# A change to a kernel

A Trainium2 kernel in Tile. Each change is traced through the code before it is run; then its result is given, and at the end why.

## The inputs

The reference program's inputs, by name, type and shape:

~~~text
x: float32 [2, 256, 256]
ctx_1024: float32 [2, 4096, 256]
mask_1x1xSxS2_if1: int32 [1, 1, 256, 4096]
mask_SxS2_ff0: float32 [256, 4096]
L0_xattn_Wq: float32 [256, 256]
L0_xattn_bq: float32 [256]
L0_xattn_Wk: float32 [256, 256]
L0_xattn_bk: float32 [256]
L0_xattn_Wv: float32 [256, 256]
L0_xattn_bv: float32 [256]
L0_xattn_Wo: float32 [256, 256]
L0_xattn_bo: float32 [256]
L0_attn_norm_w: float32 [256]
L0_attn_in_w: float32 [1024, 256]
L0_attn_in_b: float32 [1024]
L0_attn_dwa_k: float32 [512, 1, 4]
L0_attn_dwa_b: float32 [512]
L0_attn_A: float32 [512, 16]
L0_attn_Bm: float32 [16, 512]
L0_attn_sym_k: float32 [512, 1, 9]
L0_attn_sym_b: float32 [512]
L0_attn_pw_w: float32 [512, 512]
L0_attn_pw_b: float32 [512]
L0_attn_ha_w: float32 [256, 512]
L0_attn_ha_b: float32 [256]
L0_attn_hb_w: float32 [256, 512]
L0_attn_hb_b: float32 [256]
L0_attn_fuse_w: float32 [512, 512]
L0_attn_fuse_b: float32 [512]
L0_attn_out_w: float32 [256, 512]
L0_attn_out_b: float32 [256]
L0_ffn_ln1_g: float32 [256]
L0_ffn_ln1_b: float32 [256]
L0_ffn_w1: float32 [1024, 256]
L0_ffn_b1: float32 [1024]
L0_ffn_ln2_g: float32 [1024]
L0_ffn_ln2_b: float32 [1024]
L0_ffn_w2: float32 [256, 1024]
L0_ffn_b2: float32 [256]
L1_xattn_Wq: float32 [256, 256]
L1_xattn_bq: float32 [256]
L1_xattn_Wk: float32 [256, 256]
L1_xattn_bk: float32 [256]
L1_xattn_Wv: float32 [256, 256]
L1_xattn_bv: float32 [256]
L1_attn_Wq: float32 [256, 1024]
L1_attn_Wk: float32 [256, 1024]
L1_attn_Wv: float32 [256, 1024]
L1_attn_Wo: float32 [1024, 256]
L1_ffn_expert_embeddings: float32 [8, 256]
L1_ffn_first_linear: float32 [8, 512, 256]
L1_ffn_second_linear: float32 [8, 256, 512]
~~~

## The kernel

This version passes the check below. Parts that the changes do not touch are left out, as marked.

~~~python
from contextlib import ExitStack
import numpy as np
import concourse.bass as bass
import concourse.tile as tile
from concourse import mybir
from concourse.masks import make_identity
from concourse._compat import with_exitstack
F32 = mybir.dt.float32
F32R = mybir.dt.float32r
BF16 = mybir.dt.bfloat16
I32 = mybir.dt.int32
AF = mybir.ActivationFunctionType
ALU = mybir.AluOpType
AX = mybir.AxisListType
P = 128
B = 2
S = 256
NTOK = B * S
NT = NTOK // P
D = 256
S2 = 4096
# ... lines 22 to 30 stand in the diff
        for g in list(live):
            try:
                next(g)
            except StopIteration:
                live.remove(g)
class Kernel:
    def __init__(self, tc, T, out, ctx):
        self.tc, self.nc, self.T, self.out, self.ctx = tc, tc.nc, T, out, ctx
        nc = self.nc
        self.pers = ctx.enter_context(tc.tile_pool(name="pers", bufs=1))
        self.sm = ctx.enter_context(tc.tile_pool(name="sm", bufs=4))
        pers = self.pers
# ... lines 43 to 49 stand in the diff
        nc.vector.tensor_copy(self.identb, self.ident)
        self.ones = pers.tile([P, P], F32, name="ones")
        nc.gpsimd.memset(self.ones, 1.0)
        self.nhalf = pers.tile([P, NT], F32, name="nhalf")
        nc.gpsimd.memset(self.nhalf, -0.5)
        self.round = pers.tile([P, 1], F32, name="round")
        nc.gpsimd.memset(self.round, ROUND)
        self.mv = pers.tile([P, NT, 2], F32, name="mvx")
        self.rs = pers.tile([P, NT, 2], F32, name="rsx")
        self.flip = 0
    def open_psum(self, ones, twos, accs=0):
        es = ExitStack()
        self.ps1, self.ps2, self.ps3 = (
            es.enter_context(self.tc.tile_pool(name=f"{n}{ones}", bufs=k, space=bass.MemoryType.PSUM)) if k else None
            for n, k in (("ps1", ones), ("ps2", twos), ("ps3", accs))
        )
        return es
    def bank(self, name):
        return self.ps1.tile([P, 512], F32, name=name, tag="ps1")
    def bank2(self, name):
        return self.ps2.tile([P, 2, 512], F32, name=name, tag="ps2")
    def evac(self, out, in_):
        self.flip ^= 1
        if self.flip:
            self.nc.vector.tensor_copy(out, in_)
        else:
            self.nc.scalar.copy(out, in_)
    def bcast_load(self, dst, src):
        n = src.shape[0]
        self.nc.sync.dma_start(dst, src.rearrange("(o n) -> o n", o=1).to_broadcast([P, n]))
    def rstd(self, out, var, eps):
        nc = self.nc
        n = var.shape[1]
        ve = self.sm.tile([P, NT], F32, name="ve", tag="ve")
        nc.vector.tensor_scalar(ve[:, :n], var, eps, None, ALU.add)
        nc.gpsimd.tensor_tensor(out, ve[:, :n], self.nhalf[:, :n], ALU.pow)
    def stats(self, t):
        st = self.sm.tile([P, 6], F32, name="bst", tag="bst")
        self.nc.vector.bn_stats(st, self.x[:, t, :])
        self.nc.vector.bn_aggr(self.mv[:, t, :], st)
    def layernorm(self, dst, src, eps=1e-5):
        nc = self.nc
        mv = self.sm.tile([P, NT, 2], F32, name="mv", tag="mv")
        for t in range(NT):
            st = self.sm.tile([P, 6], F32, name="bst", tag="bst")
            nc.vector.bn_stats(st, src[:, t, :])
            nc.vector.bn_aggr(mv[:, t, :], st)
        rs = self.sm.tile([P, NT], F32, name="rs", tag="rs")
        self.rstd(rs, mv[:, :, 1], eps)
        for t in range(NT):
            nc.vector.tensor_scalar(
                dst[:, t, :], src[:, t, :], mv[:, t, 0:1], rs[:, t : t + 1], ALU.subtract, ALU.mult
            )
    def to_T(self, dst, src, scale=None):
        nc = self.nc
        for c in range(2):
            ps = self.bank("psT")
            for t in range(NT):
                nc.tensor.transpose(ps[:, t * P : (t + 1) * P], src[:, t, c * P : (c + 1) * P], self.ident)
            if scale is None:
                self.evac(dst[:, c, :], ps)
            else:
                nc.vector.tensor_scalar(dst[:, c, :], ps, scale[:, c : c + 1], None, ALU.mult)
    def project_T(self, w, m, rhs, nk, emit, width=NTOK):
        for i in range(m):
            ps = self.bank("psP")
            for k in range(nk):
                self.nc.tensor.matmul(ps[:, :width], lhsT=w(k, i), rhs=rhs[:, k, :], start=k == 0, stop=k == nk - 1)
            emit(i, ps[:, :width])
    def l0_xattn(self):
        nc, T, tc = self.nc, self.T, self.tc
        H, HD, VD, NJ = 16, 16, 17, 8
        NP = H // 2
        es = ExitStack()
        self.keep = ExitStack()
        lk = self.lk = self.keep.enter_context(tc.tile_pool(name="lk", bufs=1))
        a1 = es.enter_context(tc.tile_pool(name="a1", bufs=1))
# ... lines 127 to 130 left out
        bias = a1.tile([P, 4], F32, name="bqk0")
# ... lines 132 to 144 left out
            return lk.tile([P, 2, n], F32, name="part", tag="part", bufs=2)
# ... lines 146 to 152 left out
        def project_k(b, f, j, ct):
# ... lines 154 to 160 left out
            part = part_tile(512, b + f == 0)
# ... lines 162 to 209 left out
        for j in range(NJ):
# ... lines 211 to 213 left out
            if j == 2:
                for f in range(2):
# ... lines 216 to 222 left out
                    part = part_tile(NTOK, True)
# ... lines 224 to 245 left out
        wo = lk.tile([P, 2, D], F32, name="wo")
        bo = a1.tile([P, D], F32, name="bo")
        sel = lk.tile([P, VD], F32, name="sel")
# ... lines 249 to 257 left out
        parts = [a1.tile([P, 2, 4, 32], BF16, name=f"parts{i}") for i in range(2)]
# ... lines 259 to 284 left out
        def project_v(b, j, ct):
# ... lines 286 to 290 left out
            for a in range(2):
                ps = self.bank("psV").rearrange("p (r e) -> p r e", r=2)
                for i in range(2):
                    for k in range(2):
                        n0 = (2 * a + i) * P
# ... lines 296 to 305 left out
        def take_max(u, mx, msh):
            nm = self.sm.tile([P, 4], F32, name="nm0", tag="nm0")
            nc.vector.tensor_reduce(nm, mx, AX.X, ALU.max, negate=True)
            sp = parts[u % 2]
            eng = nc.vector if u == NU - 1 else nc.gpsimd
            for i in range(3):
# ... lines 312 to 315 left out
                if i < 2:
# ... lines 317 to 320 left out
                    nm = rest
# ... lines 322 to 347 left out
        def weights_part(qz, kst, msh, par, j, p, sts, on_vector):
            nc.tensor.matmul(
                sts[0], lhsT=self.identb, rhs=addT[:, j].rearrange("p a q -> p (a q)"), start=True, stop=False,
                skip_group_check=True,
# ... lines 352 to 376 left out
        def weigh(av, vf, p, hp, par, j):
            for h in range(2):
                for a in range(2):
                    c = 32 * (2 * h + a)
                    o = ((2 * h + a) * H + 2 * hp + par) * VD
                    nc.tensor.matmul(
                        av[c : c + 32, :], lhsT=vf[:, o : o + 32], rhs=p[:, h, a, :],
                        start=j == 0 and par == 0, stop=j == NJ - 1, tile_position=(0, c), skip_group_check=True,
                    )
# ... lines 386 to 463 left out
        NU = B * NP
        mx, msh, avs, vf, cxo, pt = {}, {}, {}, {}, {}, {}
# ... lines 466 to 513 left out
        for _ in range(8):
# ... lines 515 to 576 left out
        self.ring = self.ctx.enter_context(self.tc.tile_pool(name="ring", bufs=24, side="right"))
    def slot(self, name, shape):
        n = int(np.prod(shape))
        assert n <= 1024
        t = self.ring.tile([P, 1024], F32, name=name, tag="w")[:, :n]
        if len(shape) == 2:
            t = t.rearrange("p (a b) -> p a b", a=shape[0])
        elif len(shape) == 3:
            t = t.rearrange("p (a b c) -> p a b c", a=shape[0], b=shape[1])
        return t
    def load(self, src):
        t = self.slot("w", src.shape[1:])
        self.nc.sync.dma_start(t, src)
        return t
# ... lines 591 to 601 left out
        rs = self.rs[:, t0 : t0 + 2, :]
# ... lines 603 to 613 left out
        ps = self.bank("psT").rearrange("p (c s) -> p c s", c=2)
# ... lines 615 to 623 left out
        nc, T, lk, cw = self.nc, self.T, self.lk, self.cw
# ... lines 625 to 656 left out
        def first():
            for _ in range(12):
                yield
            big = lk.tile([P, 4160], F32, name="big", tag="madd")
            PAD = self.PAD
            n = 4 * B * (S + 2 * PAD)
            val = F["val"] = big[:, 0:n].rearrange("p (c b s) -> p c b s", c=4, b=B)
            F["gate"] = big[:, n:].rearrange("p (c b s) -> p c b s", c=4, b=B)
            self.nc.gpsimd.memset(val[:, :, :, 0:PAD], 0.0)
            self.nc.gpsimd.memset(val[:, :, :, PAD + S :], 0.0)
            yield from self.bring_in(0, "val")
            for n, _ in enumerate(self.second_conv(0)):
                yield
                if n % 3 == 2:
                    yield
# ... lines 672 to 675 left out
    def bring_in(self, b, part, pairs=False):
# ... lines 677 to 718 left out
    def quantize_weight(self, n, w, q, parts=1):
# ... lines 720 to 727 left out
        ps = self.bank("psW")
# ... lines 729 to 747 left out
    def l0_rest(self, slow):
        nc, T, tc, F = self.nc, self.T, self.tc, self.F
        es = ExitStack()
        b1 = es.enter_context(tc.tile_pool(name="b1", bufs=1))
        b2 = es.enter_context(tc.tile_pool(name="b2", bufs=2))
# ... lines 753 to 767 left out
        row = b1.tile([P, 3, D], F32, name="rows")
        for i, n in enumerate(("g1", "be1", "b2")):
            self.bcast_load(row[:, i, :], T["f0_" + n])
        w2 = [self.load(T["f0_w2"][:, 4 * k : 4 * k + 4]) for k in range(2)]
# ... lines 772 to 828 left out
        def residual(b):
            for t in range(2 * b, 2 * b + 2):
                r = self.rs[:, t, 0:1]
                nm = b2.tile([P, 2], F32, name="nmr", tag="nmr", bufs=4)
# ... lines 833 to 841 left out
        def fuse_first(b):
            yps[b] = self.quads(self.bank2("psY"))
            for i in range(4):
                nc.tensor.matmul(
                    yps[b][:, i, :], lhsT=fab[:, i * P : (i + 1) * P], rhs=a16[b], start=i % 2 == 0, stop=False,
                    skip_group_check=True,
# ... lines 848 to 913 left out
        def ffn(t):
# ... lines 915 to 918 left out
            rs = b2.tile([P, 1], F32, name="rsf", tag="rsf", bufs=4)
# ... lines 920 to 930 left out
            psT = self.ps1.tile([P, 2, P], BF16, name="psTb", tag="ps1")
            for k in range(2):
                nc.tensor.transpose(psT[:, k, :], qa[:, k * P : (k + 1) * P], self.identb)
            qT = b2.tile([P, 2, P], BF16, name="qTb", tag="qTb")
# ... lines 935 to 951 left out
            st = b2.tile([P, 2, 6], F32, name="bst2", tag="bst2", bufs=4)
            for n in range(2):
                nc.vector.bn_stats(st[:, n, :], h2[:, n * 512 : (n + 1) * 512])
            mv = b2.tile([P, 2], F32, name="mv2", tag="mv2", bufs=4)
            nc.vector.bn_aggr(mv, st)
            rs = b2.tile([P, 1], F32, name="rs2", tag="rs2", bufs=4)
# ... lines 958 to 967 left out
            psT = self.ps1.tile([P, 8, P], BF16, name="psTb2", tag="ps1")
# ... lines 969 to 992 left out
        live = chain(slow[-1], self.bring_in(1, "val"))
        for n, _ in enumerate(live):
# ... lines 995 to 1005 left out
        def second():
            for _ in self.second_conv(1):
                yield
            while 1 not in yps:
                yield
            yield from heads(1)
        ternary = self.quantize_weight(2, w2, self.cst[:, 0:1024].bitcast(BF16))
        later = second()
# ... lines 1014 to 1016 left out
    def l1_xattn(self):
        nc, T, tc = self.nc, self.T, self.tc
        es = ExitStack()
        c1 = es.enter_context(tc.tile_pool(name="c1", bufs=1))
        c2 = es.enter_context(tc.tile_pool(name="c2", bufs=2))
# ... lines 1022 to 1034 left out
        qk = c1.tile([P, 2, NTOK], F32, name="qk")
# ... lines 1036 to 1039 left out
        ps = self.bank("psB")
# ... lines 1041 to 1051 left out
        def scores(t, ctxT, mask, res):
            sc = c2.tile([P, S2], F32, name="sc", tag="sc")
            for kb in range(8):
                ps = self.bank2("psS1")[:, 0, :]
                for k in range(2):
                    nc.tensor.matmul(
                        ps, lhsT=qk[:, k, t * P : (t + 1) * P], rhs=ctxT[kb][:, k, :], start=k == 0, stop=k == 1
                    )
                nc.vector.scalar_tensor_tensor(
                    sc[:, kb * 512 : (kb + 1) * 512], ps, sb[:, t : t + 1],
                    mask[kb // 2][:, (kb % 2) * 512 : (kb % 2 + 1) * 512], ALU.add, ALU.add,
                )
                yield
            nm = self.sm.tile([P, 1], F32, name="nm1", tag="nm1")
            nc.vector.tensor_reduce(nm, sc, AX.X, ALU.max, negate=True)
            su = self.sm.tile([P, 1], F32, name="su1", tag="su1")
            nc.scalar.activation(sc, sc, AF.Exp, bias=nm, accum_out=su)
            rc = self.sm.tile([P, 1], F32, name="rc1", tag="rc1")
            nc.vector.reciprocal(rc, su)
            res.append((sc, rc))
        def weigh(t, sc, rc, cn):
            av = self.bank("av1")[:, :D]
            def add(i, pT):
                for c in range(4):
                    nc.tensor.matmul(
                        av, lhsT=pT[:, c, :], rhs=cn[i][:, c, :], start=i + c == 0, stop=i == 7 and c == 3
                    )
            before = None
            for i in range(8):
                ps = self.bank2("psT1")[:, 0, :]
                for c in range(4):
                    nc.tensor.transpose(
                        ps[:, c * P : (c + 1) * P], sc[:, (4 * i + c) * P : (4 * i + c + 1) * P], self.ident
                    )
                pT = c2.tile([P, 4, P], F32, name="pT", tag="pT", bufs=3)
                self.evac(pT.rearrange("p a b -> p (a b)"), ps)
                if before is not None:
                    add(*before)
                before = (i, pT)
                yield
            add(*before)
            u = c2.tile([P, D], F32, name="u", tag="u")
            nc.vector.tensor_scalar(u, av, rc, None, ALU.mult)
            ps = self.bank2("psU")[:, 0, 0:D]
            for k in range(2):
                nc.tensor.transpose(ps[:, k * P : (k + 1) * P], u[:, k * P : (k + 1) * P], self.ident)
            uT = c2.tile([P, 2, P], F32, name="uT", tag="uT")
            nc.vector.tensor_copy(uT.rearrange("p a b -> p (a b)"), ps)
            ps = self.bank2("psO1")[:, 0, 0:D]
# ... lines 1101 to 1103 left out
            nc.vector.tensor_tensor(self.x[:, t, :], self.x[:, t, :], ps, ALU.add)
        masks, res, last = [], [], []
        for b in range(B):
            ctxT = [self.load(T["ctxT"][b, :, :, kb * 512 : (kb + 1) * 512]) for kb in range(8)]
            if b == 0:
                masks.append(get_mask(0))
            cn = [self.load(T["ctx"][b, :, 4 * i : 4 * i + 4, :]) for i in range(8)]
            if b == 0:
                masks.append(get_mask(1))
            for qc in range(2):
                t = 2 * b + qc
                interleave(scores(t, ctxT, masks[qc], res), *last)
                last = [weigh(t, *res[t], cn)]
        interleave(*last)
        es.close()
    def l1_attn(self):
# ... lines 1120 to 1360 stand in the diff
    k = Kernel(tc, T, out, ctx)
# ... lines 1362 to 1388 stand in the diff
    return a.reshape(-1, P, *a.shape[1:]).swapaxes(0, 1)
def layout(i):
    t = {"x": i["x"], "cst": constants()}
    ctx = i["ctx_1024"]
    t["ctxT"] = ctx.transpose(0, 2, 1).reshape(B, 2, P, S2).swapaxes(1, 2)
    t["ctx"] = ctx.reshape(B, NKC, P, D).swapaxes(1, 2)
    m = i["mask_1x1xSxS2_if1"].reshape(S, S2)
    t["x0_mask"] = m
    t["x0_maskT"] = m.T.reshape(8, 4, P, S).transpose(2, 0, 1, 3)
    t["x0_wq"] = chunks(i["L0_xattn_Wq"].T)
    t["x0_wkv"] = np.stack([chunks(i[f"L0_xattn_W{n}"].T) for n in "kv"], axis=1)
    p = np.arange(P)
    t["x0_b"] = np.concatenate([chunks(i[f"L0_xattn_b{n}"]) for n in "qk"], axis=1)
    t["x0_sel"] = (p[:, None] % 32 == np.arange(17)[None, :]).astype(np.float32)
    t["x0_wo"] = chunks(i["L0_xattn_Wo"].T)
    t["x0_bv"], t["x0_bo"] = i["L0_xattn_bv"], i["L0_xattn_bo"]
    a = {k[8:]: v for k, v in i.items() if k.startswith("L0_attn_")}
    t["a0_in"] = chunks(a["in_w"].T)
    t["a0_A"] = np.concatenate([chunks(a["A"]), np.zeros((P, 4, 16), np.float32)], axis=2)
    bm = np.concatenate([a["Bm"], np.zeros((16, 512), np.float32)])
    t["a0_BmT"] = chunks(np.concatenate([bm] * 4).T)
    t["a0_pwn"] = chunks(a["pw_w"])
    t["a0_hbn"], t["a0_fun"] = chunks(a["hb_w"]), chunks(a["fuse_w"][:, :256])
    t["a0_pw_b"], t["a0_ha_b"] = a["pw_b"], a["ha_b"]
    for n in ("ha", "hb", "fuse", "out"):
        t[f"a0_{n}"] = chunks(a[n + "_w"].T)
    t["a0_out_b"] = a["out_b"]
    cols = [chunks(a[n]) for n in ("norm_w", "in_b", "dwa_b", "sym_b", "pw_b", "fuse_b", "ha_b", "hb_b")]
    cols += [chunks(a["dwa_k"][:, 0]).reshape(P, 16), chunks(a["sym_k"][:, 0]).reshape(P, 36)]
    small = np.zeros((P, 88), np.float32)
    cols = np.concatenate(cols, axis=1)
    small[:, : cols.shape[1]] = cols
    t["a0_small"] = small
    f = {k[7:]: v for k, v in i.items() if k.startswith("L0_ffn_")}
    t["f0_w1"], t["f0_w2"] = chunks(f["w1"].T), chunks(f["w2"].T)
    t["f0_g1"], t["f0_be1"], t["f0_g2"], t["f0_be2"] = f["ln1_g"], f["ln1_b"], f["ln2_g"], f["ln2_b"]
    t["f0_b1"], t["f0_b2"] = f["b1"], f["b2"]
    t["x1_wqk"] = np.concatenate([chunks(i["L1_xattn_Wq"].T), chunks(i["L1_xattn_Wk"])], axis=1)
    t["x1_wv"] = chunks(i["L1_xattn_Wv"].T)
# ... lines 1428 to 1435 stand in the diff
    t["m_w2"] = i["L1_ffn_second_linear"].transpose(2, 0, 1).reshape(4, P, 8, D).transpose(1, 2, 0, 3)
    return {k: np.ascontiguousarray(v) for k, v in t.items()}
def kernel(**inputs):
    import concourse.bacc as bacc
    from concourse.bass_utils import run_bass_kernel_spmd
    nc = bacc.Bacc("TRN2", target_bir_lowering=False, num_devices=1)
    arrays, T = {}, {}
    for name, a in layout({k: np.asarray(v) for k, v in inputs.items()}).items():
        arrays[f"in_{name}"] = a
        T[name] = nc.dram_tensor(f"in_{name}", a.shape, mybir.dt.from_np(a.dtype), kind="ExternalInput").ap()
    out = nc.dram_tensor("out_0", (B, S, D), F32, kind="ExternalOutput").ap()
    with tile.TileContext(nc) as tc:
        tile_perceiver(tc, T, out)
    r = run_bass_kernel_spmd(nc, [arrays], core_ids=[0])
    return r.results[0]["out_0"]
~~~

## The check

Each version is built for the chip and then run in the instruction-level simulator with its race detector on. The run must end, and the outputs must be finite and agree with the reference within bounds. A version can fail by a data race, a semaphore race, a deadlock, NaN or inf, wrong values, a read of memory that it has not written, or a refusal by the build. The simulator fills memory that was never written with NaN and refuses most reads of bytes that still belong to an earlier tile. Tile gives a tile its slot at its first write; tiles of one tag take their slots in the order in which the code first writes them, while other ready work may be reordered; a deadlock over slots is found when the kernel is built.

## Change 1, to the kernel above

~~~diff
--- before.py
+++ after.py
@@ -22,9 +22,9 @@
 NKC = S2 // P
 BIG = 3.0e38
 ROUND = 12582912.0
-C_ROT, C_TRI, C_CAUS = 0, 128, 256
-C_COS, C_SIN, C_IOTA, C_LT, C_OWN = 384, 640, 896, 960, 1024
-C_END = 1032
+C_TRI, C_CAUS = 0, 128
+C_COS, C_SIN, C_IOTA, C_LT = 256, 512, 768, 832
+C_END = 896
 def interleave(*gens):
     live = list(gens)
     while live:
@@ -43,7 +43,7 @@
         self.x = pers.tile([P, NT, D], F32, name="x")
         self.xn = pers.tile([P, NT, D], F32, name="xn")
         self.xnT = pers.tile([P, 2, NTOK], F32, name="xnT")
-        self.cst = pers.tile([P, C_END], F32, name="cst")
+        self.cst = pers.tile([P, 1024], F32, name="cst")
         self.ident = pers.tile([P, P], F32, name="ident")
         make_identity(nc, self.ident)
         self.identb = pers.tile([P, P], BF16, name="identb")
@@ -1120,241 +1120,383 @@
         nc, T, tc = self.nc, self.T, self.tc
         es = ExitStack()
         d1 = es.enter_context(tc.tile_pool(name="d1", bufs=1))
-        rp = ExitStack()
-        d0 = rp.enter_context(tc.tile_pool(name="d0", bufs=2))
-        nc.sync.dma_start(self.cst, T["cst"])
+        d2 = es.enter_context(tc.tile_pool(name="d2", bufs=2))
+        cst = self.cst
+        nc.sync.dma_start(cst[:, 0:C_END], T["cst"])
+        emb = self.emb = self.pers.tile([P, 2, 8], F32, name="emb")
+        nc.sync.dma_start(emb, T["m_emb"])
         w = {n: [self.load(T["a1_w" + n][:, k]) for k in range(2)] for n in "qkv"}
         wo = [self.load(T["a1_wo"][:, 4 * i : 4 * i + 4]) for i in range(2)]
-        self.layernorm(self.xn, self.x)
-        self.to_T(self.xnT, self.xn)
-        cst = self.cst
-        rT = {}
-        for n in "qk":
-            r = d1.tile([P, 8, NTOK], F32, name=n + "T")
-            rT[n] = r
-            def rope(i, ps, n=n, r=r):
-                raw = d0.tile([P, B, S], F32, name="raw", tag="raw")
-                nc.scalar.mul(raw.rearrange("p b s -> p (b s)"), ps, 0.125 if n == "q" else 1.0)
-                ro = self.bank2("psR")[:, 0, :]
+        groups = [(b, hg) for hg in range(4) for b in range(B)]
+        probs = {(g, i): self.slot("p4", (2, 2, S)) for g in range(8) for i in range(2)}
+        self.m_w = [[self.load(T["m_w" + n][:, e]) for n in "12"] for e in range(8)]
+        ps = [self.bank("psT") for _ in range(2)]
+        for ts in ([0, 1, 2], [3]):
+            for t in ts:
+                self.stats(t)
+            n0, n1 = ts[0], ts[-1] + 1
+            self.rstd(self.rs[:, n0:n1, 0], self.mv[:, n0:n1, 1], 1e-5)
+            for t in ts:
+                nc.vector.tensor_scalar(
+                    self.xn[:, t, :], self.x[:, t, :], self.mv[:, t, 0:1], self.rs[:, t, 0:1], ALU.subtract, ALU.mult
+                )
+                for c in range(2):
+                    nc.tensor.transpose(
+                        ps[c][:, t * P : (t + 1) * P], self.xn[:, t, c * P : (c + 1) * P], self.ident
+                    )
+            for c in range(2):
+                self.evac(self.xnT[:, c, n0 * P : n1 * P], ps[c][:, n0 * P : n1 * P])
+        rT = {(n, g): d1.tile([P, 2, NTOK], F32, name=f"{n}T{g}") for g in range(4) for n in "qk"}
+        v = [d1.tile([P, 1024], F32, name=f"v{t}") for t in range(NT)]
+        raws = {}
+        def project(n, g, a):
+            ps = self.bank("psP")
+            for k in range(2):
+                c = (2 * g + a) * P
                 nc.tensor.matmul(
-                    ro, lhsT=cst[:, C_ROT : C_ROT + P], rhs=raw.rearrange("p b s -> p (b s)"), start=True, stop=True
-                )
-                ri = r[:, i, :].rearrange("p (b s) -> p b s", b=B)
-                sn = d0.tile([P, B, S], F32, name="sn", tag="sn")
+                    ps, lhsT=w[n][k][:, c : c + P], rhs=self.xnT[:, k, :], start=k == 0, stop=k == 1
+                )
+            if a == 0:
+                raws[n, g] = d2.tile([P, 2, NTOK], F32, name="raw", tag="raw")
+            nc.scalar.mul(raws[n, g][:, a, :], ps, 0.125 if n == "q" else 1.0)
+        def turn(n, g, part):
+            r, raw = rT[n, g], raws[n, g]
+            sn = raws.get((n, g, "sn"))
+            if part == 0:
+                sn = raws[n, g, "sn"] = d2.tile([P, 2, NTOK], F32, name="sn", tag="sn")
+                for out, col in ((sn, C_SIN), (r, C_COS)):
+                    nc.vector.tensor_tensor(
+                        out.rearrange("p a (b s) -> p (a b) s", b=B), raw.rearrange("p a (b s) -> p (a b) s", b=B),
+                        cst[:, col : col + S].unsqueeze(1).to_broadcast([P, 2 * B, S]), ALU.mult,
+                    )
+            else:
+                nc.vector.tensor_tensor(r[:, 0, :], r[:, 0, :], sn[:, 1, :], ALU.subtract)
+                nc.vector.tensor_tensor(r[:, 1, :], r[:, 1, :], sn[:, 0, :], ALU.add)
+        def values(t, n):
+            ps = self.bank("psV1")
+            for k in range(2):
+                nc.tensor.matmul(
+                    ps, lhsT=self.xnT[:, k, t * P : (t + 1) * P], rhs=w["v"][k][:, n * 512 : (n + 1) * 512],
+                    start=k == 0, stop=k == 1,
+                )
+            nc.scalar.copy(v[t][:, n * 512 : (n + 1) * 512], ps)
+        sts, sums = {}, {}
+        def scores(g):
+            b, hg = groups[g]
+            st = [self.bank2("psS2").rearrange("p h (q k) -> p h q k", q=2) for _ in range(2)]
+            q, k = rT["q", hg], rT["k", hg]
+            for qc in range(2):
+                nk = P if hg < 2 and qc == 0 else S
+                for a in range(2):
+                    for j in range(4):
+                        r = slice(32 * j, 32 * j + 32)
+                        nc.tensor.matmul(
+                            st[j // 2][:, j % 2, qc, :nk],
+                            lhsT=q[r, a, b * S + qc * P : b * S + (qc + 1) * P], rhs=k[r, a, b * S : b * S + nk],
+                            start=a == 0, stop=a == 1, tile_position=(32 * j, 0), skip_group_check=True,
+                        )
+            sts[g] = st
+        def widths(hg):
+            return [(0, 1, P), (1, 2, S)] if hg < 2 else [(0, 2, S)]
+        def maxima(g, i):
+            hg = groups[g][1]
+            st, p = sts[g][i], probs[g, i]
+            nm = self.sm.tile([P, 2, 2], F32, name="nm4", tag="nm4")
+            su = sums[g, i] = self.sm.tile([P, 2, 2], F32, name="su4", tag="su4", bufs=6)
+            if hg < 2:
+                for qc in range(2):
+                    dg = st[:, :, qc, qc * P : (qc + 1) * P]
+                    nc.vector.tensor_tensor(
+                        dg, dg, cst[:, C_CAUS : C_CAUS + P].unsqueeze(1).to_broadcast([P, 2, P]), ALU.add
+                    )
+            for q0, q1, n in widths(hg):
+                nc.vector.tensor_reduce(nm[:, :, q0:q1], st[:, :, q0:q1, :n], AX.X, ALU.max, negate=True)
+                for h in range(2):
+                    for qc in range(q0, q1):
+                        nc.scalar.activation(
+                            p[:, h, qc, :n], st[:, h, qc, :n], AF.Exp, bias=nm[:, h, qc : qc + 1],
+                            accum_out=su[:, h, qc : qc + 1],
+                        )
+        def divide(g, i):
+            p, su = probs[g, i], sums[g, i]
+            nc.vector.reciprocal(su, su)
+            for q0, q1, n in widths(groups[g][1]):
+                pp = p[:, :, q0:q1, :n]
                 nc.vector.tensor_tensor(
-                    sn, ro.rearrange("p (b s) -> p b s", b=B),
-                    cst[:, C_SIN : C_SIN + S].unsqueeze(1).to_broadcast([P, B, S]), ALU.mult,
-                )
-                nc.vector.tensor_tensor(
-                    ri, raw, cst[:, C_COS : C_COS + S].unsqueeze(1).to_broadcast([P, B, S]), ALU.mult
-                )
-                nc.vector.tensor_tensor(ri, ri, sn, ALU.add)
-            self.project_T(lambda k, i, n=n: w[n][k][:, i * P : (i + 1) * P], 8, self.xnT, 2, rope)
-        rp.close()
-        d2 = es.enter_context(tc.tile_pool(name="d2", bufs=2))
-        v = d1.tile([P, NT, 1024], F32, name="v1")
-        for t in range(NT):
-            ps = self.bank2("psV1")
-            for n in range(2):
-                for k in range(2):
+                    pp, pp, su[:, :, q0:q1].unsqueeze(3).to_broadcast([P, 2, q1 - q0, n]), ALU.mult
+                )
+        pTs = {}
+        def transpose(g, j, eng):
+            causal = groups[g][1] < 2
+            blocks = [(0, 0), (0, 1), (1, 1)] if causal else [(0, 0), (0, 1), (1, 0), (1, 1)]
+            ps = self.bank("psT2")
+            for n, (kc, qc) in enumerate(blocks):
+                nc.tensor.transpose(
+                    ps[:, n * P : (n + 1) * P], probs[g, j // 2][:, j % 2, qc, kc * P : (kc + 1) * P], self.ident
+                )
+            pT = pTs[g, j] = d2.tile([P, 512], F32, name="pT2", tag="pT2", bufs=5)
+            n = len(blocks) * P
+            (nc.scalar.copy if eng == "A" else nc.vector.tensor_copy)(pT[:, :n], ps[:, :n])
+        ots = {}
+        def weigh(g, i):
+            b, hg = groups[g]
+            if i == 0:
+                ots[g] = self.bank("ot").rearrange("p (h s) -> p h s", h=2)
+            for kc in range(2):
+                q0 = P if hg < 2 and kc == 1 else 0
+                for par in range(2):
+                    h = 4 * hg + 2 * i + par
                     nc.tensor.matmul(
-                        ps[:, n, :], lhsT=self.xnT[:, k, t * P : (t + 1) * P],
-                        rhs=w["v"][k][:, n * 512 : (n + 1) * 512], start=k == 0, stop=k == 1,
-                    )
-            self.evac(v[:, t, :], ps.rearrange("p a b -> p (a b)"))
-        oT = d1.tile([P, 8, NTOK], F32, name="oT")
-        qT, kT = rT["q"], rT["k"]
-        def softmax(b, hg):
-            causal = hg < 2
-            probs = []
-            for qc in range(2):
-                nk = P * (qc + 1) if causal else S
-                st = self.bank2("psS2").rearrange("p a (h k) -> p (a h) k", h=2)
-                for par in range(2):
-                    for hh in range(2):
-                        r = slice(64 * par, 64 * par + 64)
-                        nc.tensor.matmul(
-                            st[:, 2 * par + hh, :nk],
-                            lhsT=qT[r, 2 * hg + hh, b * S + qc * P : b * S + (qc + 1) * P],
-                            rhs=kT[r, 2 * hg + hh, b * S : b * S + nk],
-                            start=True, stop=True,
-                        )
-                if causal:
-                    dg = st[:, :, qc * P : (qc + 1) * P]
-                    nc.vector.tensor_tensor(
-                        dg, dg, cst[:, C_CAUS : C_CAUS + P].unsqueeze(1).to_broadcast([P, 4, P]), ALU.add
-                    )
-                nm = self.sm.tile([P, 4], F32, name="nm4", tag="nm4")
-                nc.vector.tensor_reduce(nm, st[:, :, :nk], AX.X, ALU.max, negate=True)
-                su = self.sm.tile([P, 4], F32, name="su4", tag="su4")
-                p = d2.tile([P, 4, S], F32, name="p4", tag="p4", bufs=4)
-                for i in range(4):
-                    nc.scalar.activation(
-                        p[:, i, :nk], st[:, i, :nk], AF.Exp, bias=nm[:, i : i + 1], accum_out=su[:, i : i + 1]
-                    )
-                rc = self.sm.tile([P, 4], F32, name="rc4", tag="rc4")
-                nc.vector.reciprocal(rc, su)
-                nc.vector.tensor_tensor(
-                    p[:, :, :nk], p[:, :, :nk], rc.unsqueeze(2).to_broadcast([P, 4, nk]), ALU.mult
-                )
-                probs.append(p)
-            return probs
-        def weigh(b, hg, probs):
-            causal = hg < 2
-            blocks = [(0, 0), (0, 1), (1, 1)] if causal else [(0, 0), (0, 1), (1, 0), (1, 1)]
-            nb = len(blocks) * P
-            ot = self.bank("ot").rearrange("p (h s) -> p h s", h=2)
-            for par in range(2):
-                psT = self.bank2("psT2")
-                for hh in range(2):
-                    for n, (kc, qc) in enumerate(blocks):
-                        nc.tensor.transpose(
-                            psT[:, hh, n * P : (n + 1) * P],
-                            probs[qc][:, 2 * par + hh, kc * P : (kc + 1) * P], self.ident,
-                        )
-                pT = d2.tile([P, 2, 512], F32, name="pT2", tag="pT2", bufs=2)
-                self.evac(pT[:, :, :nb], psT[:, :, :nb])
-                for hh in range(2):
-                    h = 4 * hg + 2 * hh + par
-                    for kc in range(2):
-                        q0 = P if causal and kc == 1 else 0
-                        nc.tensor.matmul(
-                            ot[64 * par : 64 * par + 64, hh, q0:],
-                            lhsT=v[:, 2 * b + kc, 64 * h : 64 * h + 64],
-                            rhs=pT[:, hh, kc * S : kc * S + S - q0],
-                            start=kc == 0, stop=kc == 1,
-                        )
-            self.evac(oT[:, 2 * hg : 2 * hg + 2, b * S : (b + 1) * S], ot)
-        groups = [(b, hg) for b in range(B) for hg in range(4)]
-        before = None
-        for gr in [*groups, None]:
-            probs = softmax(*gr) if gr else None
-            if before:
-                weigh(*before)
-            before = gr and (*gr, probs)
-        for t in range(NT):
-            ps = self.bank2("psO2")[:, 0, 0:D]
+                        ots[g][64 * par : 64 * par + 64, i, q0:], lhsT=v[2 * b + kc][:, 64 * h : 64 * h + 64],
+                        rhs=pTs[g, 2 * i + par][:, kc * S : kc * S + S - q0], start=kc == 0, stop=kc == 1,
+                        tile_position=(0, 64 * par), skip_group_check=True,
+                    )
+            if i == 1:
+                nc.vector.tensor_copy(rT["q", hg][:, :, b * S : (b + 1) * S], ots[g])
+        def project_out(t):
+            ps = self.bank("psO2")[:, 0:D]
             for k in range(8):
                 nc.tensor.matmul(
-                    ps, lhsT=oT[:, k, t * P : (t + 1) * P], rhs=wo[k // 4][:, k % 4, :], start=k == 0, stop=k == 7
-                )
-            nc.vector.tensor_tensor(self.x[:, t, :], self.x[:, t, :], ps, ALU.add)
+                    ps, lhsT=rT["q", k // 2][:, k % 2, t * P : (t + 1) * P], rhs=wo[k // 4][:, k % 4, :],
+                    start=k == 0, stop=k == 7,
+                )
+            return ps
+        def pair(n, g):
+            for a in range(2):
+                project(n, g, a)
+        pair("q", 0)
+        pair("k", 0)
+        turn("q", 0, 0)
+        turn("q", 0, 1)
+        for n in range(2):
+            values(0, n)
+        turn("k", 0, 0)
+        turn("k", 0, 1)
+        values(1, 0)
+        pair("q", 1)
+        scores(0)
+        values(1, 1)
+        maxima(0, 0)
+        turn("q", 1, 0)
+        pair("k", 1)
+        maxima(0, 1)
+        turn("q", 1, 1)
+        values(2, 0)
+        values(2, 1)
+        divide(0, 0)
+        turn("k", 1, 0)
+        turn("k", 1, 1)
+        scores(1)
+        divide(0, 1)
+        for n in range(2):
+            values(3, n)
+        maxima(1, 0)
+        maxima(1, 1)
+        later = [("q", 2), ("k", 2), ("q", 3), ("k", 3)]
+        for g in range(6):
+            n = later[g] if g < 4 else None
+            engs = "AAAA" if n else "AVAV"
+            transpose(g, 0, engs[0])
+            transpose(g, 1, engs[1])
+            scores(g + 2)
+            divide(g + 1, 0)
+            if n:
+                project(*n, 0)
+            transpose(g, 2, engs[2])
+            transpose(g, 3, engs[3])
+            divide(g + 1, 1)
+            weigh(g, 0)
+            maxima(g + 2, 0)
+            if n:
+                project(*n, 1)
+            weigh(g, 1)
+            maxima(g + 2, 1)
+            if n:
+                turn(*n, 0)
+                turn(*n, 1)
+        route = self.l1_ffn(project_out)
+        for j in range(4):
+            transpose(6, j, "AVAV"[j])
+        divide(7, 0)
+        divide(7, 1)
+        weigh(6, 0)
+        weigh(6, 1)
+        for j in range(4):
+            transpose(7, j, "AVAV"[j])
+        live = [route(0)]
+        next(live[0])
+        weigh(7, 0)
+        weigh(7, 1)
+        n = 0
+        while live:
+            n += 1
+            if n in (2, 5, 8):
+                live.append(route(n // 3 + 1))
+            for r in list(live):
+                if next(r, live) is live:
+                    live.remove(r)
         es.close()
-    def l1_ffn(self):
-        nc, T, tc = self.nc, self.T, self.tc
+        self.experts()
+    def l1_ffn(self, project_out):
+        nc, tc = self.nc, self.tc
         E, CAP = 8, 64
         cst = self.cst
-        es = ExitStack()
-        e1 = es.enter_context(tc.tile_pool(name="e1", bufs=1))
-        e2 = es.enter_context(tc.tile_pool(name="e2", bufs=2))
-        emb = e1.tile([P, 2, E], F32, name="emb")
-        nc.sync.dma_start(emb, T["m_emb"])
-        w1 = [self.load(T["m_w1"][:, e]) for e in range(E)]
-        w2 = [self.load(T["m_w2"][:, e]) for e in range(E)]
-        self.layernorm(self.xn, self.x)
-        self.to_T(self.xnT, self.xn)
-        ps = self.bank("psD").rearrange("p (t e) -> p t e", e=E)
-        for t in range(NT):
+        e1 = self.e1 = self.ctx.enter_context(tc.tile_pool(name="e1", bufs=1, side="right"))
+        one = e1.tile([P, NT, E], F32, name="one")
+        cum = e1.tile([P, NT, E], F32, name="cum")
+        wpT = self.wpT = e1.tile([P, E // 2, NTOK], F32, name="wpT")
+        psG = []
+        before = cst[:, C_LT : C_LT + E * E].rearrange("p (a b) -> p a b", a=E)
+        self.psG = psG
+        def small(name, shape):
+            return e1.tile([P] + shape, F32, name=name, tag=name, bufs=3)
+        def route(t):
+            ps = project_out(t)
+            yield
+            x = self.x[:, t, :]
+            nc.vector.tensor_tensor(x, x, ps, ALU.add)
+            self.stats(t)
+            self.rstd(self.rs[:, t, 0:1], self.mv[:, t, 1:2], 1e-5)
+            xn = self.xn[:, t, :]
+            nc.vector.tensor_scalar(xn, x, self.mv[:, t, 0:1], self.rs[:, t, 0:1], ALU.subtract, ALU.mult)
+            yield
+            ps = self.bank("psT")[:, 0:D]
+            for c in range(2):
+                nc.tensor.transpose(ps[:, c * P : (c + 1) * P], xn[:, c * P : (c + 1) * P], self.ident)
+            xT = small("xT", [2, P])
+            nc.scalar.copy(xT.rearrange("p a b -> p (a b)"), ps)
+            yield
+            ps = self.bank("psD")[:, 0:E]
             for k in range(2):
-                nc.tensor.matmul(
-                    ps[:, t, :], lhsT=self.xnT[:, k, t * P : (t + 1) * P], rhs=emb[:, k, :], start=k == 0, stop=k == 1
-                )
-        dot = e1.tile([P, NT, E], F32, name="dot")
-        nc.vector.tensor_copy(dot, ps[:, 0:NT, :])
-        rank = e1.tile([P, NT, E], F32, name="rank")
-        before = cst[:, C_LT : C_LT + E * E].rearrange("p (a b) -> p a b", a=E)
-        for t in range(NT):
-            row = dot[:, t, :].unsqueeze(1).to_broadcast([P, E, E])
-            col = dot[:, t, :].unsqueeze(2).to_broadcast([P, E, E])
-            gt = e2.tile([P, E, E], F32, name="gt", tag="gt")
-            eq = e2.tile([P, E, E], F32, name="eq", tag="eq")
+                nc.tensor.matmul(ps, lhsT=xT[:, k, :], rhs=self.emb[:, k, :], start=k == 0, stop=k == 1)
+            dot = small("dot", [E])
+            nc.vector.tensor_copy(dot, ps)
+            mx = small("mxd", [1])
+            nc.vector.tensor_reduce(mx, dot, AX.X, ALU.max)
+            wt = small("wt", [E])
+            nc.vector.tensor_tensor(wt, dot, mx.to_broadcast([P, E]), ALU.subtract)
+            nc.scalar.activation(wt, wt, AF.Exp)
+            row = dot.unsqueeze(1).to_broadcast([P, E, E])
+            col = dot.unsqueeze(2).to_broadcast([P, E, E])
+            gt, eq = small("gt", [E, E]), small("eq", [E, E])
+            nc.vector.tensor_tensor(eq, row, col, ALU.is_equal)
             nc.vector.tensor_tensor(gt, row, col, ALU.is_gt)
-            nc.vector.tensor_tensor(eq, row, col, ALU.is_equal)
             nc.vector.tensor_tensor(eq, eq, before, ALU.mult)
             nc.vector.tensor_tensor(gt, gt, eq, ALU.add)
-            nc.vector.tensor_reduce(rank[:, t, :], gt, AX.X, ALU.add)
-        sel = e1.tile([P, NT, E], F32, name="selx")
-        nc.vector.tensor_scalar(sel, rank, 1.5, None, ALU.is_lt)
-        mx = e1.tile([P, NT], F32, name="mxd")
-        nc.vector.tensor_reduce(mx, dot, AX.X, ALU.max)
-        wt = e1.tile([P, NT, E], F32, name="wt")
-        nc.vector.tensor_tensor(wt, dot, mx.unsqueeze(2).to_broadcast([P, NT, E]), ALU.subtract)
-        nc.scalar.activation(wt, wt, AF.Exp)
-        nc.vector.tensor_tensor(wt, wt, sel, ALU.mult)
-        su = e1.tile([P, NT], F32, name="sud")
-        nc.vector.tensor_reduce(su, wt, AX.X, ALU.add)
-        nc.vector.reciprocal(su, su)
-        nc.vector.tensor_tensor(wt, wt, su.unsqueeze(2).to_broadcast([P, NT, E]), ALU.mult)
-        one = e1.tile([P, NT, E], F32, name="one")
-        nc.vector.tensor_scalar(one, wt, 0.0, None, ALU.is_gt)
-        ps = self.bank("psC").rearrange("p (t e) -> p t e", e=E)
-        for t in range(NT):
-            for u in range(t + 1):
+            rank = small("rank", [E])
+            nc.vector.tensor_reduce(rank, gt, AX.X, ALU.add)
+            nc.vector.scalar_tensor_tensor(wt, rank, 1.5, wt, ALU.is_lt, ALU.mult)
+            o = one[:, t, :]
+            nc.vector.tensor_scalar(o, wt, 0.0, None, ALU.is_gt)
+            if t < NT - 1:
+                if t == 0:
+                    nc.vector.tensor_copy(cum[:, 1, :], o)
+                else:
+                    nc.vector.tensor_tensor(cum[:, t + 1, :], cum[:, t, :], o, ALU.add)
+            ps = self.bank("psC")[:, 0:E]
+            nc.tensor.matmul(ps, lhsT=cst[:, C_TRI : C_TRI + P], rhs=o, start=True, stop=t == 0)
+            if t:
+                nc.tensor.matmul(ps, lhsT=self.ones, rhs=cum[:, t, :], start=False, stop=True)
+            su = small("sud", [1])
+            nc.vector.tensor_reduce(su, wt, AX.X, ALU.add)
+            nc.vector.reciprocal(su, su)
+            nc.vector.tensor_scalar(wt, wt, su, None, ALU.mult)
+            yield
+            place = small("place", [E])
+            nc.vector.tensor_tensor(place, ps, o, ALU.mult)
+            pick, wp = self.slot("pick", (E, CAP)), self.slot("wp", (E, CAP))
+            nc.vector.tensor_tensor(
+                pick, cst[:, C_IOTA : C_IOTA + CAP].unsqueeze(1).to_broadcast([P, E, CAP]),
+                place.unsqueeze(2).to_broadcast([P, E, CAP]), ALU.is_equal,
+            )
+            nc.vector.tensor_tensor(wp, pick, wt.unsqueeze(2).to_broadcast([P, E, CAP]), ALU.mult)
+            yield
+            if t == 0:
+                psG.append(self.bank2("psG"))
+            for c in range(2):
                 nc.tensor.matmul(
-                    ps[:, t, :], lhsT=self.ones if u < t else cst[:, C_TRI : C_TRI + P], rhs=one[:, u, :],
-                    start=u == 0, stop=u == t,
-                )
-        place = e1.tile([P, NT, E], F32, name="place")
-        nc.vector.tensor_tensor(place, ps[:, 0:NT, :], one, ALU.mult)
-        nc.vector.tensor_scalar(place, place, -1.0, None, ALU.add)
-        pick = e1.tile([P, NT, E, CAP], F32, name="pick")
-        wpT = e1.tile([P, E // 2, NTOK], F32, name="wpT")
-        wps = []
-        for t in range(NT):
-            nc.vector.tensor_tensor(
-                pick[:, t], cst[:, C_IOTA : C_IOTA + CAP].unsqueeze(1).to_broadcast([P, E, CAP]),
-                place[:, t, :].unsqueeze(2).to_broadcast([P, E, CAP]), ALU.is_equal,
-            )
-            wp = e1.tile([P, E, CAP], F32, name=f"wp{t}")
-            nc.vector.tensor_tensor(
-                wp, pick[:, t], wt[:, t, :].unsqueeze(2).to_broadcast([P, E, CAP]), ALU.mult
-            )
-            wps.append(wp)
+                    psG[0][:, c, :], lhsT=xn[:, c * P : (c + 1) * P], rhs=pick.rearrange("p e s -> p (e s)"),
+                    start=t == 0, stop=t == NT - 1,
+                )
+            ps = self.bank("psW")
+            for pr in range(E // 2):
+                nc.tensor.transpose(
+                    ps[:, pr * P : (pr + 1) * P], wp[:, 2 * pr : 2 * pr + 2, :].rearrange("p e s -> p (e s)"),
+                    self.ident,
+                )
+            if t < NT - 1:
+                nc.scalar.copy(wpT[:, :, t * P : (t + 1) * P], ps.rearrange("p (a b) -> p a b", a=E // 2))
+            else:
+                self.last_wp = ps
+            yield
+        return route
+    def experts(self):
+        nc = self.nc
+        es = ExitStack()
+        e1 = es.enter_context(self.tc.tile_pool(name="e2", bufs=1))
+        E, CAP = 8, 64
+        wpT, NPR = self.wpT, E // 2
         gT = e1.tile([P, 2, E * CAP], F32, name="gT")
-        for c in range(2):
-            ps = self.bank("psG")
+        nc.scalar.copy(gT[:, 0, :], self.psG[0][:, 0, :])
+        nc.vector.tensor_copy(gT[:, 1, :], self.psG[0][:, 1, :])
+        nc.vector.tensor_copy(wpT[:, :, NTOK - P :], self.last_wp.rearrange("p (a b) -> p a b", a=NPR))
+        psF = self.bank2("psF").rearrange("p a (i d) -> p (a i) d", i=2)
+        hid, hT, ex = {}, {}, {}
+        def first(pr):
+            ps = self.bank("psI")
+            for k in range(2):
+                for i in range(2):
+                    e = 2 * pr + i
+                    nc.tensor.matmul(
+                        ps[CAP * i : CAP * (i + 1), :], lhsT=gT[:, k, e * CAP : (e + 1) * CAP],
+                        rhs=self.m_w[e][0][:, k, :], start=k == 0, stop=k == 1, tile_position=(0, CAP * i),
+                        skip_group_check=True,
+                    )
+            hid[pr] = e1.tile([P, 512], F32, name="hid", tag="hid", bufs=2)
+            nc.scalar.activation(hid[pr], ps, AF.Relu)
+        def turn(pr):
+            ps = self.bank("psJ")
+            for c in range(4):
+                nc.tensor.transpose(ps[:, c * P : (c + 1) * P], hid[pr][:, c * P : (c + 1) * P], self.ident)
+            hT[pr] = e1.tile([P, 4, P], F32, name="hTm", tag="hTm", bufs=2)
+            nc.vector.tensor_copy(hT[pr].rearrange("p a b -> p (a b)"), ps)
+        def second(pr):
+            ps = self.bank("psE")[:, 0:D]
+            for c in range(4):
+                for i in range(2):
+                    nc.tensor.matmul(
+                        ps[CAP * i : CAP * (i + 1), :], lhsT=hT[pr][:, c, CAP * i : CAP * (i + 1)],
+                        rhs=self.m_w[2 * pr + i][1][:, c, :], start=c == 0, stop=c == 3, tile_position=(0, CAP * i),
+                        skip_group_check=True,
+                    )
+            ex[pr] = e1.tile([P, D], F32, name="ex", tag="ex", bufs=2)
+            nc.scalar.copy(ex[pr], ps)
+        out = self.out.rearrange("b (t p) d -> p (b t) d", p=P)
+        def combine(pr):
             for t in range(NT):
                 nc.tensor.matmul(
-                    ps, lhsT=self.xn[:, t, c * P : (c + 1) * P], rhs=pick[:, t].rearrange("p e s -> p (e s)"),
-                    start=t == 0, stop=t == NT - 1,
-                )
-            self.evac(gT[:, c, :], ps)
-        for pr in range(E // 2):
-            ps = self.bank("psW")
-            for t in range(NT):
-                nc.tensor.transpose(
-                    ps[:, t * P : (t + 1) * P], wps[t][:, 2 * pr : 2 * pr + 2, :].rearrange("p e s -> p (e s)"),
-                    self.ident,
-                )
-            self.evac(wpT[:, pr, :], ps)
-        ex = e1.tile([P, E // 2, D], F32, name="ex")
-        for pr in range(E // 2):
-            po = self.bank("psE")[:, 0:D]
-            for i in range(2):
-                e = 2 * pr + i
-                ps = self.bank2("psI")[:, 0, 0 : 4 * CAP].rearrange("p (c s) -> p c s", c=4)
-                for c in range(4):
-                    for k in range(2):
-                        nc.tensor.matmul(
-                            ps[:, c, :], lhsT=w1[e][:, k, c * P : (c + 1) * P],
-                            rhs=gT[:, k, e * CAP : (e + 1) * CAP], start=k == 0, stop=k == 1,
-                        )
-                it = e2.tile([P, 4, CAP], F32, name="it", tag="it")
-                nc.scalar.activation(it, ps, AF.Relu)
-                for c in range(4):
-                    nc.tensor.matmul(
-                        po[CAP * i : CAP * (i + 1), :], lhsT=it[:, c, :], rhs=w2[e][:, c, :], start=c == 0, stop=c == 3
-                    )
-            self.evac(ex[:, pr, :], po)
-        out = self.out.rearrange("b (t p) d -> p (b t) d", p=P)
-        for t in range(NT):
-            ps = self.bank("psF")[:, 0:D]
-            for pr in range(E // 2):
-                nc.tensor.matmul(
-                    ps, lhsT=wpT[:, pr, t * P : (t + 1) * P], rhs=ex[:, pr, :], start=pr == 0, stop=pr == E // 2 - 1
-                )
-            nc.vector.tensor_tensor(self.x[:, t, :], self.x[:, t, :], ps, ALU.add)
-            nc.sync.dma_start(out[:, t, :], self.x[:, t, :])
+                    psF[:, t, :], lhsT=wpT[:, pr, t * P : (t + 1) * P], rhs=ex[pr], start=pr == 0 and t % 2 == 0,
+                    stop=pr == NPR - 1, skip_group_check=True,
+                )
+                if pr == NPR - 1:
+                    nc.vector.tensor_tensor(self.x[:, t, :], self.x[:, t, :], psF[:, t, :], ALU.add)
+                    nc.sync.dma_start(out[:, t, :], self.x[:, t, :])
+        first(0)
+        first(1)
+        turn(0)
+        first(2)
+        second(0)
+        turn(1)
+        first(3)
+        second(1)
+        turn(2)
+        combine(0)
+        second(2)
+        turn(3)
+        combine(1)
+        second(3)
+        combine(2)
+        combine(3)
         es.close()
 @with_exitstack
 def tile_perceiver(ctx: ExitStack, tc: tile.TileContext, T, out):
@@ -1362,27 +1504,21 @@
     E = mybir.EngineType
     with k.open_psum(3, 2, 1), tc.manual_schedule(engines={E.PE, E.DVE, E.Activation, E.Pool}):
         k.l0_xattn()
-    ctx.enter_context(k.open_psum(2, 3))
-    k.l1_xattn()
-    k.l1_attn()
-    k.l1_ffn()
+    with k.open_psum(2, 3):
+        k.l1_xattn()
+    with k.open_psum(4, 2), tc.manual_schedule(engines={E.PE, E.DVE, E.Activation, E.Pool}):
+        k.l1_attn()
 def constants():
     c = np.zeros((P, C_END), np.float32)
     p = np.arange(P)
-    for m in range(P):
-        if m % 64 < 32:
-            c[m + 32, C_ROT + m] = -1.0
-        else:
-            c[m - 32, C_ROT + m] = 1.0
     c[:, C_TRI : C_TRI + P] = p[:, None] <= p[None, :]
     c[:, C_CAUS : C_CAUS + P] = np.where(p[None, :] <= p[:, None], 0.0, -BIG)
     inv = np.float32(1.0) / np.power(np.float32(10000.0), np.arange(0, 64, 2, dtype=np.float32) / np.float32(64))
     ang = np.arange(S, dtype=np.float32)[None, :] * inv.astype(np.float32)[p % 32][:, None]
     c[:, C_COS : C_COS + S] = np.cos(ang)
     c[:, C_SIN : C_SIN + S] = np.sin(ang)
-    c[:, C_IOTA : C_IOTA + 64] = np.arange(64)
+    c[:, C_IOTA : C_IOTA + 64] = 1 + np.arange(64)
     e = np.arange(8)
-    c[:, C_OWN : C_OWN + 8] = p[:, None] // 16 == e[None, :]
     c[:, C_LT : C_LT + 64] = (e[None, :] < e[:, None]).reshape(-1)
     return c
 def chunks(a):
@@ -1428,8 +1564,10 @@
     t["x1_bqk"] = np.concatenate([chunks(i["L1_xattn_bq"]), chunks(i["L1_xattn_bk"])], axis=1)
     t["x1_bv"] = i["L1_xattn_bv"]
     t["x1_mask"] = i["mask_SxS2_ff0"]
-    for n in "qkv":
-        t[f"a1_w{n}"] = chunks(i[f"L1_attn_W{n}"])
+    for n in "qk":
+        w = i[f"L1_attn_W{n}"].reshape(D, 4, 4, 2, 32).transpose(0, 1, 3, 2, 4)
+        t[f"a1_w{n}"] = chunks(w.reshape(D, 1024))
+    t["a1_wv"] = chunks(i["L1_attn_Wv"])
     t["a1_wo"] = chunks(i["L1_attn_Wo"])
     t["m_emb"] = chunks(i["L1_ffn_expert_embeddings"].T)
     t["m_w1"] = i["L1_ffn_first_linear"].transpose(2, 0, 1).reshape(2, P, 8, 512).transpose(1, 2, 0, 3)
~~~

### Trace

1. Hunks in order.
- Constants: `C_ROT`, `C_OWN` go; `C_END = 896`; `cst` is [P, 1024].
- `l1_attn`: RoPE through permuted weights; 16 `probs` views and 16 expert weights from ring tag "w" (24 slots); scores by row tiles into two `bank2` tiles; heads written into `rT["q"]`.
- `l1_ffn`: becomes the generator `route(t)`; pool `e1` entered on `self.ctx` with `side="right"`; `psG` on tag ps2.
- `experts`: new, pool "e2", `psF` on ps2.
- Driver: `open_psum(4, 2)` (4 + 4 = 8 banks) and `manual_schedule` on PE, DVE, Activation and Pool.
- Host: iota is 1..64; Wq and Wk columns are permuted.

2. `cst`. Layer 0 uses `cst[:, 0:1024].bitcast(BF16)` as scratch, and the size 1024 covers it. The DMA fills 0:896, and `C_LT + 64 = 896` is the highest read. The triangle is inclusive, so `place` = count·o runs 1..n against iota 1..64, and 0 for an unselected token matches nothing. This equals the old −1 shift.

3. RoPE. `reshape(D,4,4,2,32).transpose(0,1,3,2,4)` gives column order (g, half, head j, 32). Chunk `2g+a` holds half a, with head j on partitions 32j..32j+31. `r0 = x0·cos − sn1` and `r1 = x1·cos + sn0` match the old C_ROT signs (−x[m+32] low, +x[m−32] high). The table index is `p % 32`, and the head is `4*hg + j`, as in `h = 4*hg + 2*i + par`.

4. Score banks. Could two row tiles write one bank? `st[j//2][:, j%2]` is a whole bank, so j = 0..3 reach four banks. Within a bank, qc = 0 finishes a = 0, 1 before qc = 1 starts. The Trainium skill, PSUM — Partial Sum Buffer, says `first_mm` clears bits and not data, so qc = 0 results survive. Causal reads stop at `:n` from `widths`, which is the written width.

5. `weigh` and the overwrite of q. `par` selects partitions 0:64 or 64:128, which are separate quadrants; kc = 0 starts and kc = 1 adds on `q0:`. Group i = 1 starts after i = 0 ended. The copy into `rT["q", hg][:, :, bS:(b+1)S]` follows `scores(g)`, and the other batch uses other columns. `project_out` chunk k = 2hg + i holds heads 2k and 2k+1, the row order of Wo. `turn(("q",3))` at g = 2 and `turn(("k",3))` at g = 3 precede `scores(6)` at g = 4.

6. ps2 with 2 slots. `scores(g+2)` needs both slots, released by the exps of `maxima(g+1, ·)` from the previous trip. `psG` and `psF` come after `maxima(7,1)`, and two tiles fit two slots.

7. ps1 with 4 slots, loop trip. First-write order is psT2, psT2, psP, psT2, psT2, ot, psP. `ot` lives until `weigh(g,1)`, which comes one tile later. Tag `pT2` has 5 slots for 4 tiles per group, each freed by `weigh`. For `su4` (6 slots), at most four are live before `divide`.

8. Ring "w". First-write order: 6 qkv loads, 2 wo, 16 `m_w` loads and `probs`. The `probs` calls precede `m_w` in the text, but their first writes are in `maxima`, after all 16 `m_w` DMAs in code order. So 8 + 16 = 24 slots are taken first, and `probs[0,0]` is tile 25. It needs a release. `m_w` is held until `experts`, and `wo` until `project_out(3)`. `w["q"]` is last read in `project("q",3,1)` at trip g = 2, and `w["k"]` at trip g = 3. `w["v"]` is last read in `values(3,1)`.

9. Does `probs[0,0]` get a slot? The earliest release is `w["v"]`, after `values(3, n)` on PE. Under `manual_schedule` the engines appear to keep the written order; the builder's lines are not printed, so both readings are traced.
- PE order: `values(1,0)`, `pair(q,1)`, `scores(0)`, `values(1,1)`, `pair(k,1)`, `values(2,·)`, `scores(1)`, `values(3,·)`.
- `scores(1)` needs both ps2 slots, held by `sts[0]` until the exps of `maxima(0,0)` and `maxima(0,1)` read them.
- Those exps write `probs[0,0]` and `probs[0,1]`, which wait on a ring slot.
- The slot waits on `values(3,·)`, which stands behind `scores(1)` on PE.
In written order this is a cycle. Activation is blocked as well: the copy in `values(1,1)` passes, but the `scalar.mul` of `pair("k",1)` and the copies of `values(2,·)` stand behind the `maxima(0,0)` exp. The ps1 banks fill, so PE stops even earlier.

10. If ready work may be reordered, does it resolve? `values(3,·)` could pass `scores(1)` in ps1 order: ps1 tiles psV1 and psP need only Activation copies. Then `w["v"]` frees 2 slots for `probs[0,0]` and `probs[0,1]`. `scores(1)` runs, and `maxima(1,0)` needs a third slot. `probs[0,0]` frees after `transpose(0,0)` and `transpose(0,1)`, whose psT2 tiles follow `values(3)` in ps1 order and need only `divide(0,0)`. That path moves. `probs[1,1]` takes the slot of `probs[0,1]` after `transpose(0,2..3)`; between them in ps1 order is `project(q,2,0)`, which needs a `raw` slot (2 slots) freed by `turn(q,1,0)`, a DVE operation independent of probs. `scores(2)` waits but holds no ps1 slot. So a freely reordering scheduler could crawl through. The cycle of step 9 depends on `manual_schedule` fixing the per-engine order, which the hand-interleaved call list and the named engines indicate.

11. An escape remains if the `slot("p4")` calls placed ahead of `m_w` reserve ring positions 9..24. Slots are given at first write, not at `tile()`, and one tag is first written in code order, so the DMAs `self.load(T["m_w"...])` come first. They run on the sync queue, which is outside the manual set, and nothing delays them.

12. Remaining places, briefly.
- Routes: rounds start t = 1, 2, 3 at n = 2, 5, 8, so `cum[t]` is written by route t−1 before route t reads it; `psG` is created at route 0's last segment before route 1 reaches it.
- `last_wp` holds one ps1 slot until its copy at the top of `experts`.
- `combine`: start on even t only, and t = 1 overwrites cleared bits on disjoint columns of the bank.
- `weigh`, `first` and `second` use column position 64, matching the output start partition.
- `emb` is added to `pers`, and `e1` opens on the right while `d1` and `d2` are open; pool-order rules are not printed.
- SBUF: `d1` 32 + 16 KiB; `d2` raw 8, sn 8, pT2 10 KiB; the total with the ring's 96 KiB cannot be formed fully, but `d1` is smaller than the old 64 KiB.

13. Weighing. The values trace as correct in steps 2 to 5. The first fault met is ring occupancy: 24 of 24 slots are held by weights when `probs[0,0]` is first written, and the only early release lies behind that write in Activation and PE order. A slot deadlock found at build is forecast. A pass would need reordering inside the manual schedule as in step 10; a pool or space refusal ranks lower.

Verdict before the run: it deadlocks (chance of passing: 27 in 100).

### Result

The version deadlocked.

~~~text
DeadlockException: Deadlock detected!
Tile p4_10308 (needed by I-10480, InstActivation from kernel.py::1216) is waiting for a slot of tag 'w' of pool 'ring' (bufs=24); all of that tag's slots are held by w_10292, w_10294, w_10296, w_10298, w_10300, w_10302, w_10304, w_10306, w_10324, w_10326, w_10328, w_10330, w_10332, w_10334, w_10336, w_10338, w_10340, w_10342, w_10344, w_10346, w_10348, w_10350, w_10352, w_10354.
Tile psS2_10525 (needed by I-10527, InstMatmult from kernel.py::1193) is waiting for a slot of tag 'ps2' of pool 'ps24' (bufs=2); all of that tag's slots are held by psS2_10453, psS2_10454.
If the tiles on a line above must be live at the same time, raise bufs= for their tag or give some of them another tag.
  line 1585, in kernel: with tile.TileContext(nc) as tc:
~~~

## Trying a fix

Steps 8 and 9 found this. The 24 holders are six qkv loads, two `wo` and sixteen `m_w`; `p4_10308` is `probs[0,0]`, and `psS2_10525` belongs to `scores(1)`. Repair: first-write `m_w` after all probabilities, since 8 + 16 then fills 24 exactly.

~~~diff
--- before.py
+++ after.py
@@ -1130,5 +1130,4 @@
         groups = [(b, hg) for hg in range(4) for b in range(B)]
         probs = {(g, i): self.slot("p4", (2, 2, S)) for g in range(8) for i in range(2)}
-        self.m_w = [[self.load(T["m_w" + n][:, e]) for n in "12"] for e in range(8)]
         ps = [self.bank("psT") for _ in range(2)]
         for ts in ([0, 1, 2], [3]):
@@ -1315,4 +1314,5 @@
                 turn(*n, 0)
                 turn(*n, 1)
+        self.m_w = [[self.load(T["m_w" + n][:, e]) for n in "12"] for e in range(8)]
         route = self.l1_ffn(project_out)
         for j in range(4):
~~~

All sixteen probability tiles now fit beside the eight attention weights. After the loop, six qkv slots and twelve probability slots of groups 0 to 5 are released by earlier code, enough for sixteen `m_w`. Two `wo`, four late probabilities and `m_w` make 22; two slots remain for route 0's `pick` and `wp`, and group 7 frees more. The SBUF total with unprinted tiles, and any value fault hidden by the deadlock, remain risks, but the counts favour a pass. Chance of passing: 85 in 100.

The patched version passed the check.

The run confirms that writing `m_w` after the probabilities leaves no slot deadlock and lets the check pass; the patched version was not run on a chip. The patch cures the fault for the check. It gives up the early load: the expert weights now first claim ring slots after those of all `probs`. Another place to mend is `probs`, in a tag of its own in `d2`, as before the change, if other tiles first give up the SBUF space for it.

## Why change 1 failed

By the check's stated rule a tile takes its slot at its first write, so `probs`, though created before `m_w`, came after it in the ring. Before the change two things protected these lines: `p` came from `d2` under its own tag with `bufs=4`, so the exps needed no ring slot, and the expert weights were loaded only in `l1_ffn`, after attention.

On a chip. The build stops while the instructions are being ordered, so no program exists and nothing reaches a chip.

The trace in hindsight. Steps 8 and 9 decided it. Step 11 rightly closed the escape by call order, but its "nothing delays them" is false: the `ctxT` and `cn` tiles of `l1_xattn` hold slots of the same tag until their last reads, and the `m_w` loads must wait for slots. That wait does not change the order of first writes. Step 9 rested on a guess that `manual_schedule` keeps written order; the deadlock supports it and rules out the crawl of step 10. Step 9 is false in "so PE stops even earlier": `pair("k", 1)` and the two `values(2, n)` put four tiles into the 4 ps1 slots, and the message shows a matmul waiting for a ps2 slot, with no ps1 wait. Step 12 left pool order and SBUF space open. The patched version keeps the same pools and tile sizes and passed, so neither refuses the build.

To carry over. When working tiles are moved into a tag that also holds prefetched weights, count the slots held at each tile's first write, not at its `tile()` call. If the tag is full, check that the first release does not depend on that write, whether through engine order, through data or through a wait for a slot of another tag.
